# A change to a kernel

A Trainium2 kernel in raw Bass. Each change is traced through the code before it is run; then its result is given, and at the end why.

## The inputs

The reference program's inputs, by name, type and shape:

~~~text
x: float32 [4, 128, 512]
ctx_512: float32 [4, 2048, 256]
L0_xattn_Wq: float32 [512, 512]
L0_xattn_bq: float32 [512]
L0_xattn_Wk: float32 [256, 512]
L0_xattn_bk: float32 [512]
L0_xattn_Wv: float32 [256, 512]
L0_xattn_bv: float32 [512]
L0_attn_D: float32 [512]
L0_attn_Lambda_re: float32 [64]
L0_attn_Lambda_im: float32 [64]
L0_attn_log_dt: float32 [512]
L0_attn_W_re: float32 [512, 64]
L0_attn_W_im: float32 [512, 64]
L0_ffn_w_gate: float32 [512, 8]
L0_ffn_b_gate: float32 [8]
L0_ffn_W1: float32 [8, 512, 2048]
L0_ffn_b1: float32 [8, 2048]
L0_ffn_W2: float32 [8, 2048, 512]
L0_ffn_b2: float32 [8, 512]
~~~

## The kernel

This version passes the check below. Parts that the changes do not touch are left out, as marked.

~~~python
from contextlib import ExitStack
import concourse.bass as bass
from concourse import mybir
F32 = mybir.dt.float32
F32R = mybir.dt.float32r
I32 = mybir.dt.int32
U32 = mybir.dt.uint32
ALU = mybir.AluOpType
ACT = mybir.ActivationFunctionType
AX = mybir.AxisListType.X
P = 128
NB, LQ, D = 4, 128, 512
LK, DC = 2048, 256
NS = 64
NE, DM = 8, 2048
DCH, CCH, MCH = D // P, DC // P, DM // P
KCH = LK // P
NQ = 4
KPQ = KCH // NQ
AH, BL = 16, 8
HG = P // AH
MAXW = NE + (NB * LQ - NE) // P
HB_CH = 4
NB2 = 2
NSLOT = 8
NSPLIT = 4
BLOCKS = (("h", 0), ("h", 1), ("h", 2), ("o", 0), ("h", 3), ("o", 1), ("o", 2), ("o", 3))
PARTS = 2 * len(BLOCKS)
WHOLE = (6, 12, 13, 15)
HALVED = PARTS - len(WHOLE)
UNITS = 4
EPS = 1e-5
ROUND = 1.5 * 2.0 ** 23
TWO_PI = 6.283185307179586
TABLES = {}
# ... lines 36 to 41 left out
TABLE_COLS = _at
COLS = 172
S_BANK = [0, 1, 2, 3]
T0, T1, T2, O_BANK = 4, 5, 6, 7
H_BANK, T_BANK, Y_BANK = (4, 5), (6, 7), 0
FILLS = [(S_BANK[d], ("wqk", d)) for d in range(DCH)]
FILLS += [((T0, T1, T2, T0)[b], ("xnT", b)) for b in range(NB)] + [(O_BANK, ("bias",))]
FILLS += [(S_BANK[c], ("q", c)) for c in range(CCH)] + [(O_BANK, ("qb", 0))]
FILLS += [(S_BANK[j], ("s", 0, j)) for j in range(NQ)] + [(T0, ("qb", 1))]
for _b in range(NB - 1):
    for _j in range(NQ):
        FILLS += [((T1, T2)[_j % 2], ("pT", _b, _j)), (S_BANK[_j], ("s", _b + 1, _j))]
    FILLS.append((O_BANK, ("pv", _b)))
    if _b:
        FILLS += [(T0, ("anT", _b - 1)), (T0, ("av", _b - 1))]
FILLS += [(T0, ("anT", 2)), (T0, ("av", 2))] + [((T1, T2)[_j % 2], ("pT", 3, _j)) for _j in range(NQ)]
FILLS += [(S_BANK[0], ("uc", 0)), (S_BANK[1], ("us", 0)), (S_BANK[2], ("uc", 1)), (S_BANK[3], ("us", 1))]
FILLS += [(O_BANK, ("pv", 3))] + [((T1, T2)[_g % 2], ("k1", _g)) for _g in range(8)]
FILLS += [(T0, ("anT", 3)), (T0, ("av", 3)), (O_BANK, ("uc", 2)), (T0, ("us", 2))]
FILLS += [(T1, ("k2",)), (T2, ("k3", 0)), (T1, ("k3", 1)), (T2, ("y", 0)), (S_BANK[0], ("uc", 3)), (S_BANK[1], ("us", 3)),
          (T1, ("y", 1)), (S_BANK[2], ("x2T", 0)), (S_BANK[3], ("y", 2)), (S_BANK[2], ("lg", 0)), (O_BANK, ("x2T", 1)),
          (T0, ("y", 3)), (O_BANK, ("lg", 1)), (T2, ("x2T", 2)), (T2, ("lg", 2)), (T1, ("x2T", 3)), (T1, ("lg", 3)),
          (S_BANK[0], ("route",))]
FILLS += [(S_BANK[c], ("xs", c)) for c in range(DCH)]
FILL_NO = {}
FILL_COUNT = [0] * 8
# ... lines 68 to 70 left out
def perceiver_layer(nc, x, ctx, ctx_turned, wq_t, wkb_t, bkq, wv, bv, log_dt, w_ri, lam, d_skip,
# ... lines 72 to 74 left out
    y_rows = nc.dram_tensor("y_rows", ((NB + 1) * P, D), F32, kind="Internal").ap()
    with ExitStack() as stack:
        def sb(name, shape, dt=F32):
            return stack.enter_context(nc.sbuf_tensor(name, shape, dt))
        def sem(name):
            return stack.enter_context(nc.semaphore(name))
        bank = stack.enter_context(nc.psum_tensor("bank", [P, 8, 512], F32))
        def next_at():
            return -(-nc.sbuf_base // 32) * 32
# ... lines 84 to 95 left out
        small = sb("small", [P, 1024])
        tab = sb("tab", [P, TABLE_COLS])
        cols = sb("cols", [P, COLS])
        icols = sb("icols", [P, 24], I32)
        def table(name):
            lo, hi = TABLES[name]
            return tab[:, lo:hi]
        ident, ones = table("ident"), table("ones")
        ctx_t = [ring[:, 2 * (b % 2), :].rearrange("p (c n) -> p c n", c=CCH) for b in range(NB)]
# ... lines 105 to 129 left out
        round_v = small[:].rearrange("p (a h) -> p a h", h=D)
        zeros = work[:, 0:D]
        k_time = small[:, 0:D]
        b1_sb = small[:, 0:NE * MCH].rearrange("p (e c) -> p e c", e=NE)
# ... lines 134 to 147 left out
        def col(n):
            _next[0] += n
            assert _next[0] <= COLS
            return cols[:, _next[0] - n:_next[0]]
# ... lines 152 to 163 left out
        spare = row_stats
        logits = tab[:, TABLES["pick"][0]:TABLES["pick"][0] + NB * NE].rearrange("p (b e) -> p b e", e=NE)
        rt0 = TABLES["cos_f"][0]
        def route(i, n):
            return tab[:, rt0 + i:rt0 + i + n]
        lmax = route(0, 4)
        lsub = route(4, 32).rearrange("p (b e) -> p b e", e=NE)
# ... lines 171 to 175 left out
        rt1 = TABLES["sin_f"][0]
        lexp = tab[:, rt1:rt1 + 32].rearrange("p (b e) -> p b e", e=NE)
        nwin = tab[:, rt1 + 32:rt1 + 40]
        cum9 = tab[:, rt1 + 40:rt1 + 49]
        slot_e = tab[:, rt1 + 57:rt1 + 89].rearrange("p (b e) -> p b e", e=NE)
        slot = tab[:, rt1 + 89:rt1 + 93]
        rt2 = TABLES["cos_t"][0]
        cum_prod = tab[:, rt2:rt2 + 72].rearrange("p (e f) -> p e f", f=NE)
        slot_k = tab[:, rt2 + 72:rt2 + 88].rearrange("p (b k) -> p b k", b=NB)
        off9 = tab[:, rt2 + 88:rt2 + 97]
        rt3 = TABLES["sin_t"][0]
        seq_before = tab[:, rt3:rt3 + (NB + 1) * NE].rearrange("p (b e) -> p b e", e=NE)
        win_i = icols[:, 0:NE + 1]
        off_i = icols[:, 9:17]
# ... lines 190 to 192 left out
        d_sb = kfreq[0:1, 1, :]
        filled = [sem(f"bank{k}_filled") for k in range(8)]
        drained = [sem(f"bank{k}_drained") for k in range(8)]
        place_loaded = [sem(f"place{k}_loaded") for k in range(NSLOT)]
        params_loaded, tab_loaded, x_loaded = sem("params_loaded"), sem("tab_loaded"), sem("x_loaded")
# ... lines 198 to 202 left out
        dve_step = sem("dve_step")
        dt_ready, step_mag_ready, step_ph_ready = sem("dt_ready"), sem("step_mag_ready"), sem("step_ph_ready")
        half_ready, zeros_ready = sem("half_ready"), sem("zeros_ready")
        a_mags_ready, b_mags_ready, a_mags_used = sem("a_mags_ready"), sem("b_mags_ready"), sem("a_mags_used")
        bias_added = sem("bias_added")
# ... lines 208 to 230 left out
        def weight_place(j):
            return (0, 2, 1, 4, 5, 7, 6, 3)[j % NSLOT]
        def weight_count(j):
            return j // NSLOT + (3 if weight_place(j) < NB else 1)
        def after_fill(eng, what):
            b, n = FILL_NO[what]
            eng.wait_ge(filled[b], n)
        def after_read(eng, what):
            b, n = FILL_NO[what]
            eng.wait_ge(drained[b], n)
        def may_fill(eng, what):
            b, n = FILL_NO[what]
            if n > 1:
                eng.wait_ge(drained[b], n - 1)
            return bank[:, b, :]
        def did_fill(ins, what):
            ins.then_inc(filled[FILL_NO[what][0]], 1)
        def may_read(eng, what):
            after_fill(eng, what)
            return bank[:, FILL_NO[what][0], :]
        def did_read(ins, what):
            ins.then_inc(drained[FILL_NO[what][0]], 1)
        def sorted_tokens(eng, c, copy):
            src = may_read(eng, ("xs", c))
            did_read(copy(xs_t[:, c, 0:NB * P], src), ("xs", c))
        def window_row(offset, i):
            return nc.s_assert_within(offset + i * P, 0, NB * P,
                                      skip_runtime_bounds_check_because="windows cover only the tokens there are")
        def unit_of(e, n):
            what, i = BLOCKS[n // 2]
            return UNITS * e + (0 if what == "h" else 2) + i // 2
        def weight_part(e, n):
            what, i = BLOCKS[n // 2]
            g = n % 2
            half = ring[:, weight_place(unit_of(e, n)), :]
            if what == "h":
                half = half.rearrange("p (d m) -> p d m", d=DCH)
                return half[:, 2 * g:2 * g + 2, (i % 2) * 512:(i % 2 + 1) * 512]
            m = HB_CH * (i % 2) + 2 * g
            return half.rearrange("p (m n) -> p m n", m=8)[:, m:m + 2, :]
        def wait_block(eng, w, what, i):
            back = i < 0
            n = 2 * BLOCKS.index((what, i % 4)) + 2
            eng.wait_ge(parts_used, PARTS * w + n + (0 if back else PARTS))
        def halved(n):
            return n + 1 - len([m for m in WHOLE if m <= n])
        def block_may_copy(eng, p, w, k):
            wait_block(eng, w, "h", 2 * k + p)
            eng.wait_ge(h_lo_ready[p], 2 * w + k + 1)
            wait_block(eng, w, "o", 2 * k + p - 2)
        def block_may_relu(eng, p, w, k):
            eng.wait_ge(t_filled[p], 2 * w + k + 2)
        block = stack.enter_context(nc.Block())
        @block.sync
        def _(sp):
# ... lines 286 to 288 left out
            sp.dma_start(x_sb[:], x_rows).then_inc(x_loaded, 16)
            sp.dma_start(tab[:], tables).then_inc(tab_loaded, 16)
            def load_turned(b):
                sp.dma_start(ctx_t[b], ctx_turned[b].rearrange("(c p) n -> p c n", p=P)) \
                    .then_inc(place_loaded[2 * (b % 2)], 16)
            def load_context(b):
                sp.dma_start(ring[:, 2 * (b % 2) + 1, :], ctx[b].rearrange("(p k) c -> p (k c)", p=P)) \
                    .then_inc(place_loaded[2 * (b % 2) + 1], 16)
# ... lines 297 to 313 left out
            def load_unit(j):
                e, u = divmod(j, UNITS)
                place = ring[:, weight_place(j), :]
                if u < 2:
                    src = w1[e].rearrange("(d p) m -> p d m", p=P)[:, :, u * 1024:(u + 1) * 1024]
                    dst = place.rearrange("p (d m) -> p d m", d=DCH)
                else:
                    src = w2[e].rearrange("(m p) n -> p m n", p=P)[:, (u - 2) * 8:(u - 1) * 8, :]
                    dst = place.rearrange("p (m n) -> p m n", m=8)
                sp.dma_start(dst, src).then_inc(place_loaded[weight_place(j)], 16)
# ... lines 324 to 329 left out
            def load_b2(e):
                sp.dma_start(b2_sb[e % NB2], b2[e].partition_broadcast(P)).then_inc(b2_loaded[e % NB2], 16)
            def next_b2(e):
                sp.wait_ge(y_added, last[e] + 1)
                sp.wait_ge(b2_loaded[e % NB2], 16 * (e // NB2 + 1))
                load_b2(e + NB2)
# ... lines 336 to 353 left out
        def _(act):
# ... lines 355 to 364 left out
            def turns(first, last):
                for i in range(first, last):
                    if i < AH:
                        dst, shift = a_tab[:, i, :], phase_c[:, 0:1]
                    else:
                        dst, shift = b_sin1[:, i - AH, :], phase_c[:, 1:2]
                    ins = act.activation(dst, dt_sb, ACT.Identity, scale=step_ph[:, i:i + 1], bias=shift)
                    if i % 2:
                        ins.then_inc(turns_ready, 1)
            def a_sines(i):
                act.wait_ge(a_phase_ready, 2 * i + 2)
                sines = a_tab[:, 4 * i:4 * i + 4, :]
                act.activation(sines, sines, ACT.Sin, scale=-TWO_PI).then_inc(a_sin_ready, 1)
            def b_sines(i):
                act.wait_ge(b_turned_ready, 2 * i + 2)
                sines = b_sin1[:, 4 * i:4 * i + 4, :]
                act.activation(sines, sines, ACT.Sin, scale=-TWO_PI).then_inc(b_sin_ready, 1)
                act.wait_ge(half_ready, 2)
                sines = b_sin2[:, 4 * i:4 * i + 4, :]
                act.activation(sines, sines, ACT.Sin, scale=-TWO_PI, bias=quarter).then_inc(b_sin_ready, 1)
            def turned_rows(b):
                src = may_read(act, ("xnT", b))
                did_read(act.activation(xn1_t[:, :, b * P:(b + 1) * P], src.rearrange("p (c n) -> p c n", c=DCH),
                                        ACT.Identity), ("xnT", b))
# ... lines 389 to 393 left out
            turns(AH, AH + BL // 2)
            after_read(act, ("bias",))
            src = may_read(act, ("q", 0))
            did_read(act.activation(q_t[:, 0, :], src, ACT.Identity, bias=qbias[:, 0:1]), ("q", 0))
# ... lines 398 to 400 left out
            def softmax_exp(b, j):
                if j == 0:
                    act.wait_ge(rmax_ready, b + 1)
                if b > 0:
                    after_fill(act, ("pT", b - 1, j))
                src = may_read(act, ("s", b, j))
                did_read(act.activation(probs[:, j * 512:(j + 1) * 512], src, ACT.Exp,
                                        bias=nbias[:, b:b + 1], accum_out=rsum[:, NQ * b + j:NQ * b + j + 1]),
                         ("s", b, j))
            def turned_gate_rows(b):
                src = may_read(act, ("x2T", b))
                if b > 0:
                    after_fill(act, ("lg", b - 1))
                did_read(act.activation(xn2_t, src.rearrange("p (c n) -> p c n", c=DCH), ACT.Identity), ("x2T", b))
            def a_magnitudes(i):
                act.wait_ge(step_mag_ready, 1)
                if i == 3:
                    act.wait_ge(a_mags_used, 2)
                for k in range(4):
                    step = 4 * i + k
                    ins = act.activation(a_mags[i][:, k, :], dt_sb, ACT.Exp, scale=step_mag[:, step:step + 1])
                ins.then_inc(a_mags_ready, 1)
            def b_magnitudes(i):
                act.wait_ge(a_mags_used, (4, 3)[i])
                for k in range(4 * i, 4 * i + 4):
                    ins = act.activation(b_tab[:, k, :], dt_sb, ACT.Exp, scale=step_mag[:, AH + k:AH + k + 1])
                ins.then_inc(b_mags_ready, 1)
            def turned_probs(b, j):
                src = may_read(act, ("pT", b, j))
                if b > 0:
                    after_fill(act, ("pv", b - 1))
                did_read(act.activation(probs_t[:, KPQ * j:KPQ * j + KPQ, :],
                                        src.rearrange("p (k n) -> p k n", k=KPQ), ACT.Identity),
                         ("pT", b, j))
            def softmax(b):
                softmax_exp(b, 0)
                softmax_exp(b, 1)
                turned_probs(b, 0)
                softmax_exp(b, 2)
                turned_probs(b, 1)
                softmax_exp(b, 3)
                turned_probs(b, 2)
                turned_probs(b, 3)
# ... lines 444 to 457 left out
            def rows_high(b):
                act.wait_ge(xn2_ready, b + 1)
                act.activation(xn2_hi[b], xn2[:, b, :], ACT.Identity).then_inc(xn2_hi_ready, 1)
# ... lines 461 to 471 left out
            def split_high(e, w, n):
                unit = unit_of(e, n)
                act.wait_ge(place_loaded[weight_place(unit)], 16 * weight_count(unit))
                act.wait_ge(parts_used, PARTS * (w + 1) + n - NSPLIT + 1)
                if n == 2:
                    after_fill(act, ("xs", DCH - 1))
                act.activation(w_hi[:, n % NSPLIT, :, :], weight_part(e, n), ACT.Identity).then_inc(hi_ready, 1)
            def outputs_copy(w):
                act.wait_ge(parts_used, PARTS * w + PARTS)
                act.wait_ge(rows_sent, 16 * w + 16)
                act.activation(y_out, bank[:, Y_BANK, :], ACT.Identity).then_inc(y_copied, 1)
            def block_copy(w, k):
                block_may_copy(act, 0, w, k)
                act.activation(hid[0], bank[:, H_BANK[0], :], ACT.Identity).then_inc(h_copied[0], 1)
            def block_relu(e, w, k):
                block_may_relu(act, 0, w, k)
                for i in range(HB_CH):
                    m = 2 * HB_CH * k + i
                    ins = act.activation(hid[0][:, i * P:(i + 1) * P], bank[:, T_BANK[0], i * P:(i + 1) * P], ACT.Relu,
                                         bias=b1_sb[:, e, m:m + 1])
                ins.then_inc(h_relu[0], 1)
            def block_high(w, i):
                p, k = i % 2, i // 2
                act.wait_ge(h_relu[p], 2 * w + k + 2)
                wait_block(act, w, "o", i - 2)
                act.activation(h_hi[:, p, :, :], hid[p].rearrange("p (m s) -> p m s", m=HB_CH), ACT.Identity) \
                    .then_inc(h_hi_ready[p], 1)
# ... lines 499 to 526 left out
        def _(dve):
            steps = [0]
            def link(ins):
                steps[0] += 1
                ins.then_inc(dve_step, 1)
                dve.wait_ge(dve_step, steps[0])
# ... lines 533 to 538 left out
            def phases(turns, n, ready):
                dve.wait_ge(turns_ready, n)
                if n > 1:
                    dve.wait_ge(*((a_phase_ready, n - 1) if n <= AH // 2 + 1 else (b_phase_ready, n - AH // 2 - 1)))
                link(dve.tensor_scalar(round_v, turns, ROUND, ROUND, ALU.add, ALU.subtract))
                dve.tensor_tensor(turns, round_v, turns, ALU.subtract).then_inc(ready, 1)
            def a_phases(i):
                phases(a_tab[:, 2 * i:2 * i + 2, :], i + 1, a_phase_ready)
            def b_phases(i):
                phases(b_sin1[:, 2 * i:2 * i + 2, :], AH // 2 + i + 1, b_phase_ready)
            def b_turned(i):
                dve.wait_ge(b_phase_ready, i + 1)
                dve.wait_ge(rows_sent, 32)
                here = b_sin1[:, 2 * i:2 * i + 2, :]
                dve.scalar_tensor_tensor(out=b_sin2[:, 2 * i:2 * i + 2, :], in0=here, scalar=-0.25, in1=here,
                                         op0=ALU.is_lt, op1=ALU.add).then_inc(b_turned_ready, 1)
            norms = [0]
            def norm_stats(tiles):
                first = max(norms[0] - 1, 0) % NB
                norms[0] += 1
                for i, t in enumerate(tiles, first):
                    link(dve.bn_stats(bn6, x_sb[:, t, :]))
                    link(dve.bn_aggr(mv[:, 2 * i:2 * i + 2], bn6))
                var = mv.rearrange("p (t k) -> p t k", k=2)[:, first:first + len(tiles), 1:2]
                dve.tensor_scalar(var_eps[:, first:first + len(tiles)].unsqueeze(2), var, EPS, None, ALU.add) \
                    .then_inc(var_ready, 1)
                return norms[0], first
            def normalized(which, tiles, dst, ready):
                number, first = which
                dve.wait_ge(rstd_ready, number)
                for i, t in enumerate(tiles):
                    k = first + i
                    ins = dve.tensor_scalar(dst[i], x_sb[:, t, :], mv[:, 2 * k:2 * k + 1], rstd[:, k:k + 1],
                                            ALU.subtract, ALU.mult)
                    ins.then_inc(ready, 1)
# ... lines 574 to 594 left out
            a_phases(5)
            after_read(dve, ("bias",))
            src = may_read(dve, ("q", 1))
            did_read(dve.tensor_scalar(q_t[:, 1, :], src, qbias[:, 1:2], None, ALU.add), ("q", 1))
# ... lines 599 to 602 left out
            def quarter_max(b, j):
                src = may_read(dve, ("s", b, j))
                return dve.tensor_reduce(qmax[:, NQ * b + j:NQ * b + j + 1], src, AX, ALU.max)
            def row_bias(b):
                link(dve.tensor_reduce(rmax, qmax[:, NQ * b:NQ * b + NQ], AX, ALU.max))
                link(dve.tensor_tensor(rmax_q, rmax, q_bk[:, b:b + 1], ALU.add))
                dve.tensor_tensor(nbias[:, b:b + 1], q_bk[:, b:b + 1], rmax_q, ALU.subtract).then_inc(rmax_ready, 1)
            def a_table(i):
                dve.wait_ge(a_mags_ready, i + 1)
                dve.wait_ge(a_sin_ready, i + 1)
                rows = a_tab[:, 4 * i:4 * i + 4, :]
                dve.tensor_tensor(rows, rows, a_mags[i], ALU.mult).then_inc(a_mags_used, 1)
            def b_weighted(i, k):
                sines = (b_sin1, b_sin2)[k][:, 4 * i:4 * i + 4, :]
                dve.wait_ge(wri_loaded, 16)
                dve.wait_ge(b_sin_ready, 2 * i + k + 1)
                return dve.tensor_tensor(sines, sines, wri[:, k, :].unsqueeze(1).to_broadcast([P, 4, D]), ALU.mult)
            def b_sum(i):
                rows = slice(4 * i, 4 * i + 4)
                return dve.tensor_tensor(b_sin1[:, rows, :], b_sin1[:, rows, :], b_sin2[:, rows, :], ALU.add)
            def b_table(i):
                rows = slice(4 * i, 4 * i + 4)
                dve.wait_ge(b_mags_ready, 2 - i)
                dve.tensor_tensor(b_tab[:, rows, :], b_tab[:, rows, :], b_sin1[:, rows, :], ALU.mult) \
                    .then_inc(b_tab_ready, 1)
            def kernel_part(g):
                own = table("own").unsqueeze(1).unsqueeze(1).to_broadcast([P, 8, BL, HG])
                src = may_read(dve, ("k1", g)).rearrange("p (g b h) -> p g b h", g=8, b=BL)
                if g == 0:
                    dve.wait_ge(b_tab_ready, 2)
                dst = k_parts.rearrange("p b (h g) -> p g b h", h=HG)[:, 8 * g:8 * g + 8, :, :]
                did_read(dve.tensor_tensor(dst, src, own, ALU.mult), ("k1", g))
            def kernel_in_time():
                src = may_read(dve, ("k2",))
                link(dve.tensor_copy(k_time, src))
                dve.wait_ge(d_loaded, 16)
                did_read(dve.tensor_tensor(k_time[0:1, :], k_time[0:1, :], d_sb, ALU.add), ("k2",))
            def kernel_in_frequency():
                src = may_read(dve, ("k3", 0))
                did_read(dve.tensor_copy(kfreq[:, 0, :], src), ("k3", 0))
            def attention_out(b):
                src = may_read(dve, ("pv", b))
                link(dve.tensor_reduce(rtot, rsum[:, NQ * b:NQ * b + NQ], AX, ALU.add))
                link(dve.reciprocal(rtot, rtot))
                if b == 0:
                    after_fill(dve, ("qb", 1))
                did_read(dve.tensor_scalar(an, src[:, 0:DC], rtot, None, ALU.mult), ("pv", b))
            def values_turned(b):
                src = may_read(dve, ("anT", b))
                did_read(dve.tensor_copy(an_t, src[:, 0:DC].rearrange("p (c n) -> p c n", c=CCH)), ("anT", b))
            def values_added(b):
                src = may_read(dve, ("av", b))
                did_read(dve.tensor_tensor(x_sb[:, b, :], src, x_sb[:, b, :], ALU.add), ("av", b))
                after_read(dve, ("av", b))
                return norm_stats([b])
            def values_normalized(b, which):
                normalized(which, [b], [u_sb[:, b, :]], u_ready)
            def freq_reads(b):
                uc, us = may_read(dve, ("uc", b)), may_read(dve, ("us", b))
                kc, ks = kfreq[:, 0, :], kfreq[:, 1, :]
                cos1, cos2, sin1, sin2 = spectra[b % 2]
                if b == 0:
                    after_read(dve, ("k3", 0))
                    after_read(dve, ("k3", 1))
                dve.tensor_tensor(cos1, uc, kc, ALU.mult)
                did_read(dve.tensor_tensor(sin2, uc, ks, ALU.mult), ("uc", b))
                dve.scalar_tensor_tensor(out=cos2, in0=us, scalar=-1.0, in1=ks, op0=ALU.mult, op1=ALU.mult)
                did_read(dve.tensor_tensor(sin1, us, kc, ALU.mult), ("us", b))
            def time_reads(b):
                src = may_read(dve, ("y", b))
                did_read(dve.tensor_tensor(x_sb[:, b, :], src, x_sb[:, b, :], ALU.add), ("y", b))
                after_read(dve, ("y", b))
                return norm_stats([b])
            def time_normalized(b, which):
                normalized(which, [b], [xn2[:, b, :]], xn2_ready)
            def gate_reads(b):
                dve.wait_ge(gate_loaded, 32)
                src = may_read(dve, ("lg", b))
                did_read(dve.tensor_tensor(logits[:, b, :], src[:, 0:NE], bg_sb[:], ALU.add), ("lg", b))
            for j in range(NQ):
                ins = quarter_max(0, j)
            link(ins)
            after_read(dve, ("qb", 0))
            row_bias(0)
            src = may_read(dve, ("qb", 1))
# ... lines 688 to 697 left out
            link(ins)
            after_read(dve, ("qb", 1))
            row_bias(1)
            b_phases(3)
# ... lines 702 to 725 left out
            a_table(3)
            quarter_max(3, 1)
            which = values_added(1)
            b_weighted(0, 0)
            quarter_max(3, 2)
            b_weighted(0, 1)
            ins = quarter_max(3, 3)
            link(ins)
            row_bias(3)
            values_normalized(1, which)
            link(b_weighted(1, 0))
            link(b_sum(0))
            b_table(0)
            attention_out(2)
            link(b_weighted(1, 1))
            values_turned(2)
            link(b_sum(1))
            which = values_added(2)
            b_table(1)
            values_normalized(2, which)
            kernel_part(0)
            kernel_part(1)
            kernel_part(2)
            kernel_part(3)
            attention_out(3)
            kernel_part(4)
            values_turned(3)
            kernel_part(5)
            which = values_added(3)
            kernel_part(6)
            values_normalized(3, which)
            kernel_part(7)
            kernel_in_time()
            kernel_in_frequency()
            freq_reads(0)
            freq_reads(1)
            which = time_reads(0)
            freq_reads(2)
            time_normalized(0, which)
            which = time_reads(1)
            freq_reads(3)
            time_normalized(1, which)
            which = time_reads(2)
            gate_reads(0)
            def rows_low(b):
                dve.wait_ge(xn2_hi_ready, b + 1)
                dve.wait_ge(xn2_ready, b + 1)
                dve.tensor_tensor(xn2_lo[b], xn2[:, b, :], xn2_hi[b], ALU.subtract).then_inc(xn2_lo_ready, 1)
            rows_low(0)
            time_normalized(2, which)
            rows_low(1)
            which = time_reads(3)
            gate_reads(1)
            rows_low(2)
            time_normalized(3, which)
            gate_reads(2)
            rows_low(3)
            gate_reads(3)
            def per_e(v):
                return v.unsqueeze(2).to_broadcast([P, NB, NE])
            after_read(dve, ("lg", 3))
            link(dve.tensor_reduce(lmax, logits, AX, ALU.max))
            link(dve.tensor_tensor(first, logits, per_e(lmax), ALU.is_equal))
            link(dve.tensor_tensor(first, first, table("rank_e").unsqueeze(1).to_broadcast([P, NB, NE]), ALU.mult))
            link(dve.tensor_reduce(fmax, first, AX, ALU.max))
            dve.tensor_tensor(hot, first, per_e(fmax), ALU.is_equal).then_inc(hot_ready, 1)
            dve.tensor_tensor(lsub, logits, per_e(lmax), ALU.subtract).then_inc(lsub_ready, 1)
            link(dve.memset(seq_before[:, 0, :], 0.0))
            src = may_read(dve, ("route",))
            ranks = src[:, 0:NB * NE].rearrange("p (b e) -> p b e", e=NE)
            seq_counts = src[:, NB * NE:2 * NB * NE].rearrange("p (b e) -> p b e", e=NE)
            for b in range(NB):
                link(dve.tensor_tensor(seq_before[:, b + 1, :], seq_before[:, b, :], seq_counts[:, b, :], ALU.add))
            counts = seq_before[:, NB, :]
            did_read(dve.tensor_tensor(slot_e, seq_before[:, 0:NB, :], ranks, ALU.add), ("route",))
            before = table("before_e").rearrange("p (e f) -> p e f", f=NE)
            link(dve.tensor_tensor(cum_prod, before, counts.unsqueeze(1).to_broadcast([P, NE + 1, NE]), ALU.mult))
            link(dve.tensor_reduce(off9, cum_prod, AX, ALU.add))
            dve.tensor_scalar(nwin, counts, P / 2 - 0.5, 1.0 / P, ALU.add, ALU.mult)
            after_read(dve, ("route",))
            link(dve.tensor_tensor(slot_e, slot_e, off9[:, 0:NE].unsqueeze(1).to_broadcast([P, NB, NE]), ALU.add))
            link(dve.tensor_tensor(slot_e, slot_e, hot, ALU.mult))
            link(dve.tensor_reduce(slot, slot_e, AX, ALU.add))
            link(dve.tensor_tensor(slot_k, slot.unsqueeze(2).to_broadcast([P, NB, NB]),
                                   table("blocks").unsqueeze(1).to_broadcast([P, NB, NB]), ALU.subtract))
            for b in range(NB):
                dve.tensor_tensor(onehot[:, b, :].rearrange("p (k s) -> p k s", k=NB),
                                  table("iota").unsqueeze(1).to_broadcast([P, NB, P]),
                                  slot_k[:, b, :].unsqueeze(2).to_broadcast([P, NB, P]), ALU.is_equal) \
                    .then_inc(onehot_ready, 1)
            link(dve.tensor_scalar(nwin, nwin, ROUND, None, ALU.add))
            link(dve.tensor_scalar(nwin, nwin, ROUND, None, ALU.subtract))
            link(dve.tensor_tensor(cum_prod, before, nwin.unsqueeze(1).to_broadcast([P, NE + 1, NE]), ALU.mult))
            link(dve.tensor_reduce(cum9, cum_prod, AX, ALU.add))
            dve.tensor_copy(win_i, cum9).then_inc(windows_ready, 1)
            dve.tensor_copy(off_i, off9[:, 0:NE]).then_inc(windows_ready, 1)
            dve.tensor_copy(row_i, slot).then_inc(rows_ready, 1)
            one_ahead = [*h_copied, *t_filled, *h_relu, *h_lo_ready, y_added]
            for i, s in enumerate(one_ahead + PARTS * [parts_used]):
                dve.memset(spare[:, i:i + 1], 0.0).then_inc(s, 1)
            dve.wait_ge(lexp_ready, 1)
            link(dve.tensor_reduce(psum_e, lexp, AX, ALU.add))
            link(dve.reciprocal(prob, psum_e))
            dve.memset(xs_t[:, :, NB * P:], 0.0).then_inc(pad_ready, 1)
            dve.wait_ge(windows_ready, 2)
            bounds = [dve.value_load(win_i[0:1, 0:1], min_val=0, max_val=MAXW)]
            bounds.append(dve.value_load(win_i[0:1, 1:2], min_val=0, max_val=MAXW))
            offset = dve.value_load(off_i[0:1, 0:1], min_val=0, max_val=NB * P)
            for c in range(1, DCH, 2):
                sorted_tokens(dve, c, dve.tensor_copy)
            for c in range(DCH):
                after_read(dve, ("xs", c))
            dve.wait_ge(pad_ready, 1)
            dve.wait_ge(bias_loaded, 16)
            def block_copy(w, k):
                block_may_copy(dve, 1, w, k)
                dve.tensor_copy(hid[1], bank[:, H_BANK[1], :]).then_inc(h_copied[1], 1)
            def block_relu(e, w, k):
                block_may_relu(dve, 1, w, k)
                for i in range(HB_CH):
                    m = HB_CH * (2 * k + 1) + i
                    ins = dve.tensor_scalar(hid[1][:, i * P:(i + 1) * P], bank[:, T_BANK[1], i * P:(i + 1) * P],
                                            b1_sb[:, e, m:m + 1], 0.0, ALU.add, ALU.max)
                ins.then_inc(h_relu[1], 1)
            def block_low(w, i):
                p, k = i % 2, i // 2
                dve.wait_ge(h_hi_ready[p], 2 * w + k + 1)
                dve.tensor_tensor(h_lo[:, p, :, :], hid[p].rearrange("p (m s) -> p m s", m=HB_CH), h_hi[:, p, :, :],
                                  ALU.subtract).then_inc(h_lo_ready[p], 1)
            def low_part(e, w, n):
                dve.wait_ge(hi_ready, HALVED * w + halved(n))
                dve.tensor_tensor(w_lo[:, n % NSPLIT, :, :], weight_part(e, n), w_hi[:, n % NSPLIT, :, :],
                                  ALU.subtract).then_inc(lo_ready, 1)
            for e in range(NE):
                if e > 0:
                    bounds.append(dve.value_load(win_i[0:1, e + 1:e + 2], min_val=0, max_val=MAXW))
                    offset = dve.value_load(off_i[0:1, e:e + 1], min_val=0, max_val=NB * P)
                with dve.If(bounds[e] < bounds[e + 1]):
                    with dve.Fori(bounds[e], bounds[e + 1]) as w:
                        x_win = xs_t[:, :, bass.ds(window_row(offset, w - bounds[e]), P)]
                        dve.tensor_copy(x_hi[:], x_win).then_inc(x_hi_ready, 1)
                        dve.wait_ge(x_hi_ready, w + 1)
                        dve.tensor_tensor(x_lo[:], x_win, x_hi[:], ALU.subtract).then_inc(xw_ready, 1)
                        for n in (0, 1, 2, 3, 4, 5, 7):
                            low_part(e, w, n)
                        block_copy(w, 0)
                        block_low(w, 0)
                        block_relu(e, w, 0)
                        for n in range(8, 10):
                            low_part(e, w, n)
                        block_low(w, 1)
                        for n in range(10, 12):
                            low_part(e, w, n)
                        block_copy(w, 1)
                        block_low(w, 2)
                        block_relu(e, w, 1)
                        low_part(e, w, 14)
                        block_low(w, 3)
            for b in range(NB):
                dve.wait_ge(gathered[b], 16)
                dve.scalar_tensor_tensor(out=x_sb[:, b, :], in0=y_tok[:, b, :], scalar=prob[:, b:b + 1],
                                         in1=x_sb[:, b, :], op0=ALU.mult, op1=ALU.add).then_inc(result_ready, 1)
        @block.gpsimd
        def _(pool):
            def inverse_root(k):
                tiles = slice(0, NB) if k == 1 else slice((k - 2) % NB, (k - 2) % NB + 1)
                pool.wait_ge(var_ready, k)
                pool.tensor_tensor(rstd[:, tiles], var_eps[:, tiles], m_half[:, tiles], ALU.pow) \
                    .then_inc(rstd_ready, 1)
            pool.memset(zeros, 0.0).then_inc(zeros_ready, 1)
            pool.wait_ge(zeros_ready, 1)
            for i in range(2):
                rows = slice(i * P // 2, (i + 1) * P // 2)
                pool.dma_start(y_rows[NB * P:, :][rows], zeros[rows]).then_inc(rows_sent, 16)
            pool.wait_ge(half_ready, 1)
            for k in range(2 * NB + 1):
                inverse_root(k + 1)
            pool.wait_ge(windows_ready, 2)
            bounds = [pool.value_load(win_i[0:1, e:e + 1], min_val=0, max_val=MAXW) for e in range(NE + 1)]
            offsets = [pool.value_load(off_i[0:1, e:e + 1], min_val=0, max_val=NB * P) for e in range(NE)]
            for e in range(NE):
                pool.wait_ge(b2_loaded[e % NB2], 16 * (e // NB2 + 1))
                with pool.If(bounds[e] < bounds[e + 1]):
                    with pool.Fori(bounds[e], bounds[e + 1]) as w:
                        first_row = window_row(offsets[e], w - bounds[e])
                        pool.wait_ge(y_copied, w + 2)
                        pool.tensor_tensor(y_out, y_out, b2_sb[e % NB2], ALU.add).then_inc(y_added, 1)
                        pool.wait_ge(y_added, w + 2)
                        pool.dma_start(y_rows[bass.ds(first_row, P), :], y_out).then_inc(rows_sent, 16)
            pool.wait_ge(rows_sent, 16 * bounds[NE] + 32)
            pool.tensor_tensor(rstd, m_half, m_half, ALU.mult)
            pool.wait_ge(rows_ready, 1)
            for b in range(NB):
                pool.indirect_dma_start(y_tok[:, b, :], None, y_rows,
                                        bass.IndirectOffsetOnAxis(ap=row_i[:, b:b + 1], axis=0)) \
                    .then_inc(gathered[b], 16)
        @block.tensor
        def _(pe):
            def col_slice(c):
                return slice(c * P, (c + 1) * P)
            pe.wait_ge(qk_loaded, 32)
            for d in range(DCH):
                dst = may_fill(pe, ("wqk", d))
                for e in range(DCH):
                    ins = pe.matmul(dst[:, 0:DC + 1], wq_sb[:, e, col_slice(d)], wk_sb[:, e, :],
                                    start=e == 0, stop=e == DCH - 1)
                did_fill(ins, ("wqk", d))
            pe.wait_ge(tab_loaded, 16)
            for b in range(NB):
                dst = may_fill(pe, ("xnT", b))
                pe.wait_ge(xn1_ready, b + 1)
                for c in range(DCH):
                    ins = pe.transpose(dst[:, col_slice(c)], xn1[:, b, col_slice(c)], ident)
                did_fill(ins, ("xnT", b))
            dst = may_fill(pe, ("bias",))
            pe.wait_ge(bkq_loaded, 16)
            for c in range(CCH):
                for e in range(DCH):
                    pe.matmul(dst[:, c:c + 1], wk_sb[:, e, col_slice(c)], bkq_sb[:, e, 1:2],
                              start=e == 0, stop=e == DCH - 1)
            pe.wait_ge(bkq_ready, 1)
            did_fill(pe.matmul(dst[:, 2:3], ones, bkq_sum, start=True, stop=True), ("bias",))
            for d in range(DCH):
                after_read(pe, ("wqk", d))
            for b in range(NB):
                after_read(pe, ("xnT", b))
            for c in range(CCH):
                dst = may_fill(pe, ("q", c))
                for d in range(DCH):
                    ins = pe.matmul(dst, wqk[:, d, col_slice(c)], xn1_t[:, d, :], start=d == 0, stop=d == DCH - 1)
                did_fill(ins, ("q", c))
            def key_bias(k, batches):
                dst = may_fill(pe, ("qb", k))
                for b in batches:
                    for d in range(DCH):
                        ins = pe.matmul(dst[:, b:b + 1], xn1_t[:, d, col_slice(b)], wqb[:, d:d + 1],
                                        start=d == 0, stop=d == DCH - 1)
                did_fill(ins, ("qb", k))
            key_bias(0, (0,))
            def scores(b, j):
                dst = may_fill(pe, ("s", b, j))
                if j == 0:
                    pe.wait_ge(place_loaded[2 * (b % 2)], 16 * (b // 2 + 1))
                for c in range(CCH):
                    if b == 0 and j == 0:
                        after_read(pe, ("q", c))
                    ins = pe.matmul(dst, q_t[:, c, col_slice(b)], ctx_t[b][:, c, 512 * j:512 * (j + 1)],
                                    start=c == 0, stop=c == CCH - 1)
                did_fill(ins, ("s", b, j))
            def turn_probs(b, j):
                after_read(pe, ("s", b, j))
                dst = may_fill(pe, ("pT", b, j))
                for k in range(KPQ):
                    ins = pe.transpose(dst[:, col_slice(k)], probs[:, col_slice(KPQ * j + k)], ident)
                did_fill(ins, ("pT", b, j))
            def probs_context(b, quarters=range(NQ)):
                for j in quarters:
                    if j == 0:
                        may_fill(pe, ("pv", b))
                        pe.wait_ge(place_loaded[2 * (b % 2) + 1], 16 * (b // 2 + 1))
                    dst = bank[:, O_BANK, 0:DC]
                    after_read(pe, ("pT", b, j))
                    for k in range(KPQ * j, KPQ * j + KPQ):
                        ins = pe.matmul(dst, probs_t[:, k, :], ctx_sb[b][:, k, :], start=k == 0, stop=k == KCH - 1)
                    if j == NQ - 1:
                        did_fill(ins, ("pv", b))
            def kernel_products(g):
                dst = may_fill(pe, ("k1", g))
                a_cols = a_tab.rearrange("p a (h g) -> p (a h) g", h=HG)
                b_cols = b_tab.rearrange("p b (h g) -> p (b h) g", h=HG)
                for i in range(8):
                    ins = pe.matmul(dst[:, i * BL * HG:(i + 1) * BL * HG], a_cols[:, :, 8 * g + i],
                                    b_cols[:, :, 8 * g + i], start=True, stop=True)
                did_fill(ins, ("k1", g))
            def kernel_in_time():
                dst = may_fill(pe, ("k2",))
                after_read(pe, ("k1", 6))
                after_read(pe, ("k1", 7))
                pick = table("pick")
                for i in range(BL):
                    ins = pe.matmul(dst, pick[:, BL - 1 - i:BL - 1 - i + P], k_parts[:, i, :],
                                    start=i == 0, stop=i == BL - 1)
                did_fill(ins, ("k2",))
            def kernel_in_frequency():
                after_read(pe, ("k2",))
                for i in range(2):
                    dst = may_fill(pe, ("k3", i))
                    did_fill(pe.matmul(dst, table(("cos_f", "sin_f")[i]), k_time, start=True, stop=True), ("k3", i))
            def turn_values(b):
                dst = may_fill(pe, ("anT", b))
                after_read(pe, ("pv", b))
                for c in range(CCH):
                    ins = pe.transpose(dst[:, col_slice(c)], an[:, col_slice(c)], ident)
                did_fill(ins, ("anT", b))
            def values(b):
                dst = may_fill(pe, ("av", b))
                pe.wait_ge(wv_loaded, 16)
                after_read(pe, ("anT", b))
                for c in range(CCH):
                    ins = pe.matmul(dst, an_t[:, c, :], wv_sb[:, c, :], start=c == 0, stop=c == CCH - 1)
                did_fill(ins, ("av", b))
            def to_frequency(b):
                pe.wait_ge(u_ready, b + 1)
                for what, name in ((("uc", b), "cos_f"), (("us", b), "sin_f")):
                    dst = may_fill(pe, what)
                    did_fill(pe.matmul(dst, table(name), u_sb[:, b, :], start=True, stop=True), what)
            def to_time(b):
                after_read(pe, ("uc", b))
                after_read(pe, ("us", b))
                dst = may_fill(pe, ("y", b))
                cos1, cos2, sin1, sin2 = spectra[b % 2]
                pe.matmul(dst, table("cos_t"), cos1, start=True, stop=False)
                pe.matmul(dst, table("cos_t"), cos2, start=False, stop=False)
                pe.matmul(dst, table("sin_t"), sin1, start=False, stop=False)
                did_fill(pe.matmul(dst, table("sin_t"), sin2, start=False, stop=True), ("y", b))
            def turn_gate_rows(b):
                pe.wait_ge(xn2_ready, b + 1)
                dst = may_fill(pe, ("x2T", b))
                for c in range(DCH):
                    ins = pe.transpose(dst[:, col_slice(c)], xn2[:, b, col_slice(c)], ident)
                did_fill(ins, ("x2T", b))
            def gate(b):
                dst = may_fill(pe, ("lg", b))
                pe.wait_ge(gate_loaded, 32)
                after_read(pe, ("x2T", b))
                for c in range(DCH):
                    ins = pe.matmul(dst[:, 0:NE], xn2_t[:, c, :], wg_sb[:, c, :], start=c == 0, stop=c == DCH - 1)
                did_fill(ins, ("lg", b))
            for j in range(NQ):
                scores(0, j)
            key_bias(1, range(1, NB))
            for b in range(NB - 1):
                for j in range(NQ):
                    turn_probs(b, j)
                    scores(b + 1, j)
                    if b and j == 0:
                        turn_values(b - 1)
                    if b and j == 1:
                        values(b - 1)
                probs_context(b)
            turn_probs(3, 0)
            turn_values(2)
            turn_probs(3, 1)
            turn_probs(3, 2)
            values(2)
            turn_probs(3, 3)
            to_frequency(0)
            to_frequency(1)
            probs_context(3, (0, 1))
            pe.wait_ge(a_mags_used, 4)
            pe.wait_ge(b_tab_ready, 2)
            kernel_products(0)
            kernel_products(1)
            probs_context(3, (2,))
            kernel_products(2)
            kernel_products(3)
            probs_context(3, (3,))
            kernel_products(4)
            turn_values(3)
            kernel_products(5)
            values(3)
            kernel_products(6)
            kernel_products(7)
            to_frequency(2)
            kernel_in_time()
            kernel_in_frequency()
            to_time(0)
            to_frequency(3)
            to_time(1)
            turn_gate_rows(0)
            to_time(2)
            gate(0)
            turn_gate_rows(1)
            to_time(3)
            gate(1)
            turn_gate_rows(2)
            gate(2)
            turn_gate_rows(3)
            gate(3)
            dst = may_fill(pe, ("route",))
            pe.wait_ge(hot_ready, 1)
            pe.matmul(dst[:, 0:NB * NE], table("earlier"), hot_2d, start=True, stop=True)
            ins = pe.matmul(dst[:, NB * NE:2 * NB * NE], ones, hot_2d, start=True, stop=True)
            did_fill(ins, ("route",))
            for c in range(DCH):
                dst = may_fill(pe, ("xs", c))
                for b in range(NB):
                    pe.wait_ge(onehot_ready, b + 1)
                    pe.wait_ge(xn2_lo_ready, b + 1)
                    pe.matmul(dst, xn2_hi[b][:, col_slice(c)], onehot[:, b, :], start=b == 0, stop=False)
                    ins = pe.matmul(dst, xn2_lo[b][:, col_slice(c)], onehot[:, b, :], start=False, stop=b == NB - 1)
                did_fill(ins, ("xs", c))
            def products(e, w, what, i, dst, rows, start, stop):
                for g in range(2):
                    n = 2 * BLOCKS.index((what, i)) + g
                    if n in WHOLE:
                        unit = unit_of(e, n)
                        pe.wait_ge(place_loaded[weight_place(unit)], 16 * weight_count(unit))
                        terms = [(hid[i % 2][:, col_slice(2 * g + c)], weight_part(e, n)[:, c, :]) for c in range(2)]
                    else:
                        pe.wait_ge(lo_ready, HALVED * w + halved(n))
                        terms = [(rows(x, 2 * g + c), part[:, n % NSPLIT, c, :])
                                 for x, part in ((0, w_hi), (1, w_hi), (0, w_lo)) for c in range(2)]
                    for q, (kept, moved) in enumerate(terms):
                        ins = pe.matmul(dst, kept, moved,
                                        start=start and g == 0 and q == 0, stop=stop and g == 1 and q == len(terms) - 1)
                    ins.then_inc(parts_used, 1)
            def hidden(e, w, i):
                p, k = i % 2, i // 2
                pe.wait_ge(h_copied[p], 2 * w + k + 1)
                products(e, w, "h", i, bank[:, H_BANK[p], :], lambda x, d: (x_hi, x_lo)[x][:, d, :], True, True)
            def turn_hidden(w, i):
                p, k = i % 2, i // 2
                pe.wait_ge(h_copied[p], 2 * w + k + 2)
                pe.wait_ge(h_relu[p], 2 * w + k + 1)
                for c in range(HB_CH):
                    ins = pe.transpose(bank[:, T_BANK[p], col_slice(c)], hid[p][:, col_slice(c)], ident)
                ins.then_inc(t_filled[p], 1)
            def output(e, w, i):
                p, k = i % 2, i // 2
                pe.wait_ge(h_lo_ready[p], 2 * w + k + 2)
                products(e, w, "o", i, bank[:, Y_BANK, :], lambda x, c: (h_hi, h_lo)[x][:, p, c, :], i == 0, i == 3)
            pe.wait_ge(windows_ready, 2)
            bounds = [pe.value_load(win_i[0:1, e:e + 1], min_val=0, max_val=MAXW) for e in range(NE + 1)]
            for b in range(8):
                pe.wait_ge(drained[b], FILL_COUNT[b])
            for e in range(NE):
                with pe.If(bounds[e] < bounds[e + 1]):
                    with pe.Fori(bounds[e], bounds[e + 1]) as w:
                        pe.wait_ge(xw_ready, w + 1)
                        hidden(e, w, 0)
                        hidden(e, w, 1)
                        turn_hidden(w, 0)
                        hidden(e, w, 2)
                        turn_hidden(w, 1)
                        pe.wait_ge(y_copied, w + 1)
                        output(e, w, 0)
                        hidden(e, w, 3)
                        turn_hidden(w, 2)
                        output(e, w, 1)
                        turn_hidden(w, 3)
                        output(e, w, 2)
                        output(e, w, 3)
def shape_tables():
    import numpy as np
    t = np.zeros((P, TABLE_COLS), np.float32)
    def put(name, value):
        lo, hi = TABLES[name]
        t[:, lo:hi] = value
    p = np.arange(P)
    angle = np.pi * (((2 * p[None, :] + 1) * p[:, None]) % (4 * P)) / (2 * P)
    put("ident", np.eye(P))
    put("ones", 1.0)
    put("cos_f", np.cos(angle))
    put("sin_f", np.sin(angle))
    put("cos_t", np.cos(angle.T) / P)
    put("sin_t", np.sin(angle.T) / P)
    put("pick", np.arange(P + BL - 1)[None, :] == (BL * (p // HG) + BL - 1)[:, None])
    put("own", np.arange(HG)[None, :] == (p % HG)[:, None])
    put("earlier", p[:, None] < p[None, :])
    put("iota", np.arange(P))
    put("blocks", P * np.arange(NB))
    put("rank_e", NE - np.arange(NE))
    put("before_e", (np.arange(NE)[None, :] < np.arange(NE + 1)[:, None]).ravel())
    return t
def time_tables():
    import numpy as np
    p = np.arange(P)
    times = np.tile(np.concatenate([BL * np.arange(AH), np.arange(BL)]), (P, 1))
    turns = np.where(p[:, None] < NS, [[0.25, 0.25, 0.5]], [[0.0, 0.5, 0.75]])
    return np.concatenate([times, turns], 1).astype(np.float32)
def kernel(**inputs):
    import numpy as np
    import concourse.bacc as bacc
    from concourse.bass_utils import run_bass_kernel_spmd
    g = {k: np.asarray(v) for k, v in inputs.items()}
    nc = bacc.Bacc("TRN2", target_bir_lowering=False, num_devices=1)
    w_re_t, w_im_t = g["L0_attn_W_re"].T, g["L0_attn_W_im"].T
    lam = np.stack([g["L0_attn_Lambda_re"], g["L0_attn_Lambda_im"]], 1)
    arrays = {
        "x": g["x"].reshape(NB * LQ, D),
        "ctx": g["ctx_512"],
        "ctx_turned": g["ctx_512"].reshape(NB, P, KCH, DC).transpose(0, 3, 2, 1).reshape(NB, DC, LK),
        "wq_t": g["L0_xattn_Wq"].T,
        "wkb_t": np.concatenate([g["L0_xattn_Wk"].T, g["L0_xattn_bk"][:, None]], 1),
        "bkq": np.stack([g["L0_xattn_bk"], g["L0_xattn_bq"]], 1),
        "wv": g["L0_xattn_Wv"],
        "bv": g["L0_xattn_bv"],
        "log_dt": g["L0_attn_log_dt"],
        "w_ri": np.stack([np.concatenate([w_re_t, w_re_t]), np.concatenate([w_im_t, w_im_t])]),
        "lam": np.concatenate([lam, lam]),
        "d_skip": g["L0_attn_D"].reshape(1, D),
        "w_gate": g["L0_ffn_w_gate"],
        "b_gate": g["L0_ffn_b_gate"],
        "w1": g["L0_ffn_W1"],
        "b1": g["L0_ffn_b1"].reshape(NE, MCH, P).transpose(2, 0, 1),
        "w2": g["L0_ffn_W2"],
        "b2": g["L0_ffn_b2"],
        "times": time_tables(),
        "tables": shape_tables(),
    }
    arrays = {f"in_{k}": np.ascontiguousarray(v) for k, v in arrays.items()}
    args = [nc.dram_tensor(k, v.shape, mybir.dt.from_np(v.dtype), kind="ExternalInput").ap()
            for k, v in arrays.items()]
    out = nc.dram_tensor("out", (NB * LQ, D), F32, kind="ExternalOutput").ap()
    perceiver_layer(nc, *args, out)
    r = run_bass_kernel_spmd(nc, [arrays], core_ids=[0])
    return r.results[0]["out"].reshape(NB, LQ, D)
~~~

## The check

Each version is built for the chip and then run in the instruction-level simulator with its race detector on. The run must end, and the outputs must be finite and agree with the reference within bounds. A version can fail by a data race, a semaphore race, a deadlock, NaN or inf, wrong values, a read of memory that it has not written, or a refusal by the build. The simulator fills memory that was never written with NaN and refuses most reads of bytes that still belong to an earlier tile. The race detector takes semaphore waits and drains, with what follows from them, as order. Queue order serves between TensorE's matmuls and transposes, except in the row-tile case below; on another engine it does not order a compute instruction's write after an earlier compute instruction's read, whatever the distance. It also counts as data races, when nothing orders them, two engines on one PSUM bank and 32-partition quadrant, reads included; two matmuls from different row tiles of one tiling mode into one bank and quadrant; and two Pool instructions in which different Q7 cores both read or both write the same 16 partitions, the cores being counted from each operand's start partition. A wait on an engine's compute instruction covers its earlier compute instructions. Most reads of SBUF or PSUM bytes last written under another tensor's name are refused, padding included.

## Change 1, to the kernel above

~~~diff
--- before.py
+++ after.py
@@ -923,6 +923,11 @@
         def _(pe):
             def col_slice(c):
                 return slice(c * P, (c + 1) * P)
+            def keep_warm(n, row):
+                for _ in range(n):
+                    pe.matmul(bank[:, O_BANK, :], row[:, 0:P], row, start=True, stop=True)
+            pe.wait_ge(zeros_ready, 1)
+            keep_warm(4, zeros)
             pe.wait_ge(qk_loaded, 32)
             for d in range(DCH):
                 dst = may_fill(pe, ("wqk", d))
@@ -1102,11 +1107,14 @@
             gate(2)
             turn_gate_rows(3)
             gate(3)
+            after_read(pe, ("lg", 1))
+            keep_warm(1, tab[:, 0:512])
             dst = may_fill(pe, ("route",))
             pe.wait_ge(hot_ready, 1)
             pe.matmul(dst[:, 0:NB * NE], table("earlier"), hot_2d, start=True, stop=True)
             ins = pe.matmul(dst[:, NB * NE:2 * NB * NE], ones, hot_2d, start=True, stop=True)
             did_fill(ins, ("route",))
+            keep_warm(3, tab[:, 0:512])
             for c in range(DCH):
                 dst = may_fill(pe, ("xs", c))
                 for b in range(NB):
@@ -1145,6 +1153,7 @@
                 p, k = i % 2, i // 2
                 pe.wait_ge(h_lo_ready[p], 2 * w + k + 2)
                 products(e, w, "o", i, bank[:, Y_BANK, :], lambda x, c: (h_hi, h_lo)[x][:, p, c, :], i == 0, i == 3)
+            keep_warm(3, tab[:, 0:512])
             pe.wait_ge(windows_ready, 2)
             bounds = [pe.value_load(win_i[0:1, e:e + 1], min_val=0, max_val=MAXW) for e in range(NE + 1)]
             for b in range(8):
~~~

### Trace

1. The diff, hunk by hunk.
 - Hunk 1: defines `keep_warm(n, row)`, n matmuls of `row[:, 0:P]` by `row` into bank 7 (`O_BANK`), 512 fp32 columns, no increment. It adds `pe.wait_ge(zeros_ready, 1)` and `keep_warm(4, zeros)` at the head of the TensorE stream; `zeros` is `work[:, 0:512]`.
 - Hunk 2: after `gate(3)`, a wait on the read of `("lg", 1)` and one matmul reading `tab[:, 0:512]`; after the route fill, three more.
 - Hunk 3: three more of them before `windows_ready`.

2. Operands. The stationary operand is 128 x 128 and the moving one 128 x 512, both in SBUF. The output is 512 fp32, or 2048 bytes, exactly one bank. `start=True, stop=True` makes each its own group. This form is legal; the Trainium skill's PSUM page allows 512 fp32 columns per matmul.

3. Does TensorE read `zeros` after they are written? `pool.memset(zeros, 0.0).then_inc(zeros_ready, 1)` gives 1 and the new wait asks 1. The semaphore is only waited on, never cleared in printed lines, so Pool's own wait still passes. There is no cycle: the memset waits for nothing.

4. Are `zeros` overwritten while TensorE reads them? The printed later writer guarded on them is `b_turned`, which waits `rows_sent` 32. That count covers Pool's DMAs, not TensorE. But `a_phases(5)` precedes DVE's `may_read(dve, ("q", 1))`, and the b phases follow the a phases by the wait on `a_phase_ready` 8 in `phases`, so `b_turned` comes after that read. `("q", 1)` is filled by a TensorE instruction after all four matmuls, and a wait on it covers them. Other names over `work` are in left-out lines; nothing printed conflicts.

5. Bank 7 at the start: the first fill is `("bias",)`, n = 1, so no wait. The four warm matmuls go before it on the same queue, with the same row tile. ACT and DVE read only after `filled[7]`. Closed.

6. Bank 7 at the tail: fills of `O_BANK` end with `("x2T", 1)` and `("lg", 1)`. `after_read(pe, ("lg", 1))` waits for `drained[7]` at its last count, and `gate_reads(1)` supplies it without needing anything after `gate(3)`. The window loop reuses bank 7 as `T_BANK[1]`, where TensorE transposes first and DVE reads after `t_filled[1]`. No bank conflict.

7. Who writes `tab[:, 0:512]`? The DMA does, under `tab_loaded`, which TensorE waited for long before. But `tab` is reused: `logits` over `pick`, `route(i, n)` over `cos_f`, `lexp`, `nwin`, `cum9`, `slot_e`, `slot` over `sin_f`, `cum_prod`, `slot_k`, `off9` over `cos_t`, `seq_before` over `sin_t`. The offsets are assigned in left-out lines 36 to 41. `shape_tables` puts `ident`, `ones`, `cos_f`, `sin_f`, each 128 wide, first; in that order columns 0:512 are those four. The only full-width tables never reused are `ident`, `ones`, `earlier` and `iota`, so the slice would be clean only under an unusual order.

8. With that order, is the first `keep_warm(1, tab[:, 0:512])` ordered against DVE? DVE runs `after_read(dve, ("lg", 3))`, then `tensor_reduce(lmax, ...)` writes columns 256 to 259. The fill of `("lg", 3)` is by `gate(3)`, which is before the warm matmul, so that wait does not cover it. TensorE's wait on `("lg", 1)` is already met. The read of columns 0 to 511 and the writes of `lmax`, then `lsub`, run with no order between them.

9. The three after the route fill: DVE's `may_read(dve, ("route",))` is satisfied by the route matmul itself, before these three. DVE then writes `slot_e` at `sin_f` + 57, inside 384:512, while they read. Again nothing orders them. The three of hunk 3 come after the `xs` fills; `nwin` and `cum9` are written by DVE after `onehot` and are not held by TensorE either, as TensorE waits for `windows_ready` only after them.

10. Do these reads affect values? The products land in bank 7 and are overwritten, so the results stay right. The simulator would report an order fault, not a numeric one.

11. Weighing: the waits, bank 7 and `zeros` close. The open place is `tab[:, 0:512]`, read beside DVE's routing scratch in `cos_f` and `sin_f`; under the layout suggested by `shape_tables` it is unordered on every schedule. The remaining doubt is the left-out table order. The forecast is a data race in SBUF.

Verdict before the run: it fails with a data race (chance of passing: 20 in 100).

### Result

The version failed with a data race.

~~~text
RaceCondition: Single-core race (core 0)
WRITE(tab) without proper synchronization with prior op READ(tab) which is PE instruction #376, but this WRITE is only synchronized with PE instructions through #375.
Prior Instruction I-4289 :  PE Matmult wait:S[bank7_drained]>=9 out=[dt.float32@bank_set+3584:[[4096, 128], [1, 512]]] in=[dt.float32@tab_set:[[1251, 128], [1, 512]], dt.float32@tab_set:[[1251, 128], [1, 128]]] start_tensor_calc=True stop_tensor_calc=True tile_size=(128, 128) tile_position=(0, 0) 
Current Instruction I-2095 : DVE TensorReduce wait:S[bank5_drained]>=18 out=[dt.float32@tab_set+256:[[1251, 128], [1, 4]]] in=[dt.float32@tab_set+768:[[1251, 128], [8, 4], [1, 8]]] op=AluOpType.max axis=AxisListType.X  update:S[dve_step]++1
~~~

## Trying a fix

Steps 8 and 9 found it: DVE's `lmax` reduce, at `tab` + 256, is ordered through PE #375 only, while warm matmul #376 reads 0:512. The repair here keeps all seven tail matmuls off `route` scratch. Columns 0:256, `ident` and `ones`, are never reused.

~~~diff
--- before.py
+++ after.py
@@ -925,6 +925,6 @@
                 return slice(c * P, (c + 1) * P)
             def keep_warm(n, row):
-                for _ in range(n):
-                    pe.matmul(bank[:, O_BANK, :], row[:, 0:P], row, start=True, stop=True)
+                for _ in range(2 * n):
+                    pe.matmul(bank[:, O_BANK, 0:2 * P], row[:, 0:P], row[:, 0:2 * P], start=True, stop=True)
             pe.wait_ge(zeros_ready, 1)
             keep_warm(4, zeros)
~~~

Every tail call now reads only columns 0:256 of `tab`, written by one load that TensorE awaited; the lowest scratch starts at 256. Doubling the count keeps the total of streamed columns. The output is half of bank 7, whose earlier readers are covered by `drained[7]` at 9, and no count moves. The remaining risk is a hidden fault over `zeros` or bank 7, which is small because the first run had already reached the routing. Chance of passing: 93 in 100.

The patched version passed the check.

The run confirms that the overlap is gone and that `zeros` and bank 7 pass as patched; nothing was run on a chip. The patch cures the fault, adds no wait and gives up no overlap, but issues twice as many matmuls, the opening four included. The calls still say `tab[:, 0:512]`. That columns 0:256 "are never reused" and that "the lowest scratch starts at 256" rest partly on left-out lines. No hunk was tested alone.

## Why change 1 failed

The rule comes from the check's text: a write after another engine's read needs a wait that covers the read. Before the change, TensorE's last printed reads of `cos_f` and `sin_f` were in `to_frequency(3)`, ahead of `gate(3)`, so DVE's wait on `("lg", 3)` covered them. `keep_warm` increments nothing; only a wait on a later TensorE instruction could cover it.

By the code, only the checker objects. The overlap can happen on a chip, but the products go to bank 7, nobody reads them, and transposes overwrite them before DVE's next read. DVE's write does not depend on that read. This was not run on a chip.

The trace in hindsight. The trace's forecast was right, and step 8 decided it. Step 7 inferred the order of tables from `shape_tables`; the message bears it out with 256 for `lmax` and 768 for `logits`, six tables of 128. Step 4 rested partly on left-out lines about `work`; the patched version still reads `zeros`, in eight narrower matmuls, and the check accepts it.

Step 9's later overlaps, `slot_e` at 441 to 472 and `nwin` and `cum9`, were not reported, since the run stopped first. Step 9 is wrong in one detail: the first write of `nwin` comes before the `onehot` writes, and only its two `ROUND` steps come after them. The patched version has none of these overlaps, as its tail reads end at column 255.

To carry over. When filler matmuls read a slice of a shared table, list every later scratch view that aliases the slice, and check that each writer is held, directly or through other waits, until the filler itself, or a compute instruction or drain issued after it on its engine, has finished, not merely an earlier fill.
